# A change to a kernel

A Trainium2 kernel in raw Bass. Each change is traced through the code before it is run; then its result is given, and at the end why.

## The inputs

From the reference program:

~~~python
kernel_name = 'mk_conv_seq_d1_conv_nchw256_db4037'
_drawn_inputs = setup_inputs
def setup_inputs(seed: int = 0):
    np.random.seed(seed)
    _w = jnp.asarray
    def _rec_inputs():
        import jax
        import jax.numpy as jnp
        _gk = jax.random.key(seed)
        x = -7.109e-05 + 0.9999 * jax.random.normal(jax.random.fold_in(_gk, 1), (16, 256, 128, 128), jnp.float32)
        return x
    x = _rec_inputs()
    def _L0_conv_setup():
        import jax, jax.numpy as jnp
        import numpy as np
        EPS = 1e-12
        NUM_CLASSES = 80
        def _l2_normalize(x, axis):
            n = jnp.sqrt(jnp.sum(x * x, axis=axis, keepdims=True))
            return x / jnp.maximum(n, EPS)
        key = jax.random.key(seed)
        k1, k2, k3, k4 = jax.random.split(key, 4)
        B, C, H, W = (16, 256, 128, 128)
        N = NUM_CLASSES
        features = jax.random.normal(k1, (B, C, H, W), dtype=jnp.float32)
        centroids = jax.random.normal(k2, (N, C), dtype=jnp.float32)
        fc_w = jax.random.normal(k3, (C, C, 1, 1), dtype=jnp.float32) * 0.02
        fc_b = jax.random.normal(k4, (C,), dtype=jnp.float32) * 0.01
        return {'features': features, 'centroids': centroids, 'fc_w': fc_w, 'fc_b': fc_b}
    _L0_conv_all = _L0_conv_setup()
    _L0_conv_in = {k: v for k, v in _L0_conv_all.items() if k in ('centroids', 'fc_w', 'fc_b', )}
    del _L0_conv_all
    return {
        "x": x,
        "L0_conv_centroids": _L0_conv_in["centroids"],
        "L0_conv_fc_w": _L0_conv_in["fc_w"],
        "L0_conv_fc_b": _L0_conv_in["fc_b"],
    }
def setup_inputs(seed=0):
    import zlib
    import numpy as np
    out = dict(_drawn_inputs(seed))
    spreads = {}
    factors = {}
    for name, (base, spread) in spreads.items():
        noise = np.random.default_rng([zlib.crc32(name.encode()), seed]).standard_normal(out[name].shape)
        drawn = base * np.exp(spread * noise) if base else spread * noise
        out[name] = jnp.asarray(drawn.astype(out[name].dtype))
    for name, factor in factors.items():
        out[name] = (out[name] * factor).astype(out[name].dtype)
    return out
~~~

## The kernel

This version passes the check below.

~~~python
from contextlib import ExitStack
import concourse.bass as bass
from concourse import mybir
FP32 = mybir.dt.float32
FP32R = mybir.dt.float32r
BF16 = mybir.dt.bfloat16
I32 = mybir.dt.int32
U32 = mybir.dt.uint32
ALU = mybir.AluOpType
ACT = mybir.ActivationFunctionType
AX_X = mybir.AxisListType.X
EPS = 1e-12
def centre_smoothing_conv_kernel(nc, x, centroids, fc_w, fc_b, out):
    B, C, H, W = x.shape
    N = centroids.shape[0]
    O = fc_w.shape[0]
    P = 128
    KC = C // P
    OC = O // P
    PIX = 512
    T = PIX // P
    BLOCKS = H * W // PIX
    U = 4
    GROUPS = BLOCKS // U
    CX = C + 2
    TOTAL = B * BLOCKS
    GATHER = BLOCKS
    BLEND = BLOCKS + 2
    CONV = BLOCKS + 3
    STORE = BLOCKS + 4
    RING = BLOCKS + 4
    RING_GROUPS = RING // U
    x_v = x.rearrange("b (k p) h w -> b p k (h w)", p=P)
    out_v = out.rearrange("b (k p) h w -> b p k (h w)", p=P)
    table = nc.dram_tensor("centre_table", [N, C], FP32, kind="Internal").ap()
    ctx = ExitStack()
    with ctx:
        def sb(name, shape, dt=FP32):
            return ctx.enter_context(nc.sbuf_tensor(name, shape, dt))
        def pb(name, shape, dt=FP32):
            return ctx.enter_context(nc.psum_tensor(name, shape, dt))
        def sem(name):
            return ctx.enter_context(nc.semaphore(name))
        image = sb("image", [P, RING, T, C])
        index = sb("index", [P, RING, T], U32)
        stage = sb("stage", [P, 2, KC, PIX])
        x_hi = sb("x_hi", [P, T, CX], FP32R)
        x_lo = sb("x_lo", [P, T, C], FP32R)
        mask = sb("mask", [P, T, N], FP32R)
        tied = sb("tied", [P, T, N], BF16)
        rank = sb("rank", [P, T, N], BF16)
        order = sb("order", [P, T, N], BF16)
        best = sb("best", [P, T])
        best_rank = sb("best_rank", [P, T])
        rows = sb("rows", [P, U, T], U32)
        blend = sb("blend", [P, U, T, C])
        square = sb("square", [P, T, C], BF16)
        distance = sb("distance", [P, 2, T])
        alpha = sb("alpha", [P, 2, T])
        y_hi = sb("y_hi", [P, KC, PIX], FP32R)
        y_lo = sb("y_lo", [P, KC, PIX], FP32R)
        result = sb("result", [P, 2, OC, PIX])
        centre = sb("centre", [N, C])
        count = sb("count", [N, 2])
        class_t = sb("class_t", [P, KC, N])
        w_hi = sb("w_hi", [P, KC, O], FP32R)
        w_lo = sb("w_lo", [P, KC, O], FP32R)
        bias = sb("bias", [P, OC])
        ident = sb("ident", [P, P])
        norm = sb("norm", [N, 6])
        cent_in = blend[0:N, 0, 0, :]
        cent_sq = blend[0:N, 1, 0, :]
        w_in = blend[:, 2, 0:KC, :]
        order_i = blend[:, 3].rearrange("p t c -> p (t c)")[:, 0:T * N].bitcast(I32)
        xt_ps = pb("xt_ps", [P, T, C])
        yt_ps = pb("yt_ps", [P, KC, PIX])
        conv_ps = pb("conv_ps", [P, OC, PIX])
        sim_ps = pb("sim_ps", [P, T, N])
        sum_bank = pb("sum_bank", [P, PIX])
        sum_ps = sum_bank[0:N, 0:CX]
        s_const = sem("s_const")
        s_in = sem("s_in")
        s_setup_act = sem("s_setup_act")
        s_setup_dve = sem("s_setup_dve")
        s_setup_pe = sem("s_setup_pe")
        s_load = [sem(f"s_load{n}") for n in range(2)]
        s_gather = [sem(f"s_gather{n}") for n in range(U)]
        s_store = [sem(f"s_store{n}") for n in range(2)]
        s_table = sem("s_table")
        s_rows = [sem(f"s_rows{n}") for n in range(2)]
        s_sim = sem("s_sim")
        s_xt = sem("s_xt")
        s_best = sem("s_best")
        s_mask = sem("s_mask")
        s_index = sem("s_index")
        s_kept = sem("s_kept")
        s_hi = sem("s_hi")
        s_lo = sem("s_lo")
        s_sum = sem("s_sum")
        s_cchain = sem("s_cchain")
        s_centre = sem("s_centre")
        s_delta = sem("s_delta")
        s_dist = sem("s_dist")
        s_alpha = sem("s_alpha")
        s_y = sem("s_y")
        s_yt = sem("s_yt")
        s_y_hi = sem("s_y_hi")
        s_y_lo = sem("s_y_lo")
        s_conv = sem("s_conv")
        s_result = sem("s_result")
        block = ctx.enter_context(nc.Block())
        def done(n, each=1):
            return (n + 1) * each
        def landed(n):
            return (n + 1) * 16
        def behind(b, j, u, lag):
            least = lambda v, low: v if isinstance(v, int) else low
            return least(b, 2) * BLOCKS + least(j, 1) * U + u >= lag
        def live(b, j, u, lag):
            if not isinstance(b, int):
                return True
            if isinstance(j, int):
                return 0 <= b * BLOCKS + j * U + u - lag < TOTAL
            if b == 0:
                return lag < U
            return b < B or lag >= BLOCKS
        def schedule(eng, step):
            def group(b, j):
                for u in range(U):
                    step(b, j, u)
            def image_steps(b):
                group(b, 0)
                with eng.Fori(1, GROUPS) as j:
                    group(b, j)
            image_steps(0)
            image_steps(1)
            with eng.Fori(2, B) as b:
                image_steps(b)
            image_steps(B)
            group(B, GROUPS)
        def nth(b, j, u):
            return b * BLOCKS + j * U + u
        def ring_group(b, j, ahead=0):
            return (b * GROUPS + j + ahead) % RING_GROUPS
        def blend_place(b, j, u):
            return ring_group(b, j) * U + u + 2 if u < 2 else ring_group(b, j, 1) * U + u - 2
        @block.sync
        def _(sp):
            sp.dma_start(cent_in, centroids).then_inc(s_in, 16)
            sp.dma_start(w_in, fc_w.rearrange("(k p) c h w -> p k (c h w)", p=P)).then_inc(s_in, 16)
            sp.dma_start(bias[:, :], fc_b.rearrange("(k p) -> p k", p=P),
                         allow_slow_non_contiguous=True).then_inc(s_in, 16)
            def step(b, j, u):
                i = nth(b, j, u)
                if live(b, j, u, 0):
                    if behind(b, j, u, 2):
                        sp.wait_ge(s_xt, done(i - 2))
                    sp.dma_start(stage[:, u % 2], x_v[b, :, :, bass.ds((j * U + u) * PIX, PIX)]).then_inc(s_load[u % 2], 16)
                if live(b, j, u, STORE):
                    n = i - STORE
                    b2, j2 = (b - 2, GROUPS - 1) if isinstance(j, int) and j == 0 else (b - 1, j - 1)
                    sp.wait_ge(s_result, done(n, OC))
                    sp.dma_start(out_v[b2, :, :, bass.ds((j2 * U + u) * PIX, PIX)], result[:, u % 2]
                                 ).then_inc(s_store[u % 2], 16)
            schedule(sp, step)
            for slot in range(2):
                sp.wait_ge(s_store[slot], landed(TOTAL // 2 - 1))
        @block.gpsimd
        def _(pool):
            nc.gpsimd.memset(ident[:, :], 0.0).then_inc(s_const, 1)
            pool.wait_ge(s_const, 1)
            nc.gpsimd.affine_select(out=ident[:, :], in_=ident[:, :], compare_op=ALU.not_equal, fill=1.0, base=0,
                                    pattern=[[-1, P]], channel_multiplier=1).then_inc(s_const, 1)
            nc.gpsimd.iota(order_i, pattern=[[0, T], [-1, N]], base=N, channel_multiplier=0).then_inc(s_const, 1)
            pool.wait_ge(s_const, 3)
            nc.gpsimd.tensor_copy(order[:, :, :].rearrange("p t n -> p (t n)"), order_i).then_inc(s_const, 1)
            nc.gpsimd.memset(x_hi[:, :, C:CX].bitcast(FP32), 1.0).then_inc(s_const, 1)
            def step(b, j, u):
                if not live(b, j, u, GATHER):
                    return
                n = nth(b, j, u) - GATHER
                fresh = isinstance(j, int) and j == 0 and u == 0
                if behind(b, j, u, GATHER + U):
                    pool.wait_ge(s_gather[u], landed(T * (b * GROUPS + j - GROUPS) - 1))
                    pool.wait_ge(s_yt, done(n - U, KC))
                if fresh and behind(b, j, u, GATHER + 1):
                    pool.wait_ge(s_gather[U - 1], landed(T * GROUPS * (b - 1) - 1))
                pool.wait_ge(s_index, done(n))
                kept = index[:, bass.ds(ring_group(b, j, 1) * U + u, 1)].rearrange("p a t -> p (a t)")
                nc.gpsimd.tensor_copy(rows[:, u, 0:T // 2], kept[:, 0:T // 2]).then_inc(s_rows[0], 1)
                if fresh:
                    pool.wait_ge(s_const, 5)
                    pool.wait_ge(s_centre, b)
                    pool.dma_start(table, centre[:, :]).then_inc(s_table, 16)
                    pool.wait_ge(s_table, landed(b - 1))
                nc.gpsimd.tensor_copy(rows[:, u, T // 2:T], kept[:, T // 2:T]).then_inc(s_rows[1], 1)
                pool.wait_ge(s_const, 5)
                pool.wait_ge(s_rows[0], done(n))
                pool.wait_ge(s_rows[1], done(n))
                for t in range(T):
                    pool.indirect_dma_start(blend[:, u, t, :], None, table,
                                            bass.IndirectOffsetOnAxis(rows[:, u, t:t + 1], 0)
                                            ).then_inc(s_gather[u], 16)
            schedule(pool, step)
        @block.scalar
        def _(act):
            act.wait_ge(s_in, 48)
            nc.scalar.activation(cent_sq, cent_in, ACT.Square, accum_out=norm[:, 0:1]).then_inc(s_setup_act, 1)
            act.wait_ge(s_setup_act, 1)
            nc.scalar.activation(norm[:, 1:2], norm[:, 0:1], ACT.Sqrt).then_inc(s_setup_act, 1)
            nc.scalar.activation(norm[:, 4:5], norm[:, 0:1], ACT.Exp, scale=-1.0)
            for k in range(KC):
                act.wait_ge(s_setup_pe, k + 1)
                nc.scalar.activation(w_hi[:, k, :], conv_ps[:, k, 0:O], ACT.Copy).then_inc(s_setup_act, 1)
            def step(b, j, u):
                i = nth(b, j, u)
                if live(b, j, u, STORE):
                    n = i - STORE
                    if behind(b, j, u, STORE + 2):
                        act.wait_ge(s_store[u % 2], landed((b * GROUPS + j) * 2 + u // 2 - STORE // 2 - 1))
                    for o in range(OC):
                        act.wait_ge(s_conv, done(n, OC) - OC + o + 1)
                        nc.scalar.activation(result[:, u % 2, o], conv_ps[:, o], ACT.Relu,
                                             bias=bias[:, o:o + 1]).then_inc(s_result, 1)
                if live(b, j, u, CONV):
                    n = i - CONV
                    if behind(b, j, u, CONV + 1):
                        act.wait_ge(s_conv, done(n - 1, OC))
                    for k in range(KC):
                        act.wait_ge(s_yt, done(n, KC) - KC + k + 1)
                        nc.scalar.activation(y_hi[:, k], yt_ps[:, k], ACT.Copy).then_inc(s_y_hi, 1)
                if live(b, j, u, BLEND):
                    n = i - BLEND
                    act.wait_ge(s_delta, done(n))
                    for t in range(T):
                        nc.scalar.activation(square[:, t], blend[:, (u + 2) % U, t], ACT.Square,
                                             accum_out=distance[:, u % 2, t:t + 1]).then_inc(s_dist, 1)
                    act.wait_ge(s_dist, done(n, T))
                    if behind(b, j, u, BLEND + 2):
                        act.wait_ge(s_y, done(n - 2))
                    nc.scalar.activation(alpha[:, u % 2], distance[:, u % 2], ACT.Exp, scale=-1.0 / C).then_inc(s_alpha, 1)
                if live(b, j, u, 0):
                    act.wait_ge(s_xt, done(i))
                    if behind(b, j, u, RING):
                        act.wait_ge(s_y, done(i - RING))
                    nc.scalar.activation(image[:, bass.ds(ring_group(b, j) * U + u, 1)].rearrange("p a t c -> p (a t) c"),
                                         xt_ps[:, :, :], ACT.Copy).then_inc(s_kept, 1)
                    if behind(b, j, u, 1):
                        act.wait_ge(s_sum, done(i - 1))
                    nc.scalar.activation(x_hi[:, :, 0:C], xt_ps[:, :, :], ACT.Copy).then_inc(s_hi, 1)
            schedule(act, step)
        @block.vector
        def _(dve):
            squared, root, r, s = (norm[:, n:n + 1] for n in range(4))
            steps = [0]
            def then(ins):
                steps[0] += 1
                ins.then_inc(s_setup_dve, 1)
                dve.wait_ge(s_setup_dve, steps[0])
            dve.wait_ge(s_setup_act, 2)
            then(nc.vector.tensor_scalar(root, root, EPS, None, ALU.max))
            then(nc.vector.reciprocal(r, root))
            then(nc.vector.tensor_tensor(s, squared, r, ALU.mult))
            then(nc.vector.tensor_tensor(s, s, root, ALU.add))
            then(nc.vector.tensor_scalar(s, s, 0.5, EPS, ALU.mult, ALU.max))
            then(nc.vector.reciprocal(r, s))
            then(nc.vector.tensor_scalar(cent_sq, cent_in, r, None, ALU.mult))
            dve.wait_ge(s_setup_pe, KC + 1)
            then(nc.vector.tensor_copy(class_t[:, :, :], sim_ps[:, 0:KC, :]))
            for k in range(KC):
                dve.wait_ge(s_setup_act, 3 + k)
                then(nc.vector.tensor_tensor(w_lo[:, k, :], conv_ps[:, k, 0:O], w_hi[:, k, :].bitcast(FP32),
                                             ALU.subtract))
            dve.wait_ge(s_const, 5)
            def per_class(v):
                return v.unsqueeze(2).to_broadcast([P, T, N])
            def blended(b, j, u):
                return image[:, bass.ds(blend_place(b, j, u), 1)].rearrange("p a t c -> p (a t) c")
            def step(b, j, u):
                i = nth(b, j, u)
                if live(b, j, u, 1):
                    dve.wait_ge(s_hi, done(i - 1))
                    if behind(b, j, u, 2):
                        dve.wait_ge(s_sum, done(i - 2))
                    nc.vector.tensor_tensor(x_lo[:, :, :], xt_ps[:, :, :], x_hi[:, :, 0:C].bitcast(FP32),
                                            ALU.subtract).then_inc(s_lo, 1)
                if live(b, j, u, BLEND):
                    n = i - BLEND
                    slot = (u + 2) % U
                    dve.wait_ge(s_gather[slot], landed(T * ((b * GROUPS + j) - RING_GROUPS + (u + 2) // U + 1) - 1))
                    dve.wait_ge(s_kept, done(n))
                    nc.vector.tensor_tensor(blend[:, slot], blend[:, slot], blended(b, j, u), ALU.subtract).then_inc(s_delta, 1)
                if live(b, j, u, CONV):
                    n = i - CONV
                    if behind(b, j, u, CONV + 1):
                        dve.wait_ge(s_conv, done(n - 1, OC))
                    for k in range(KC):
                        dve.wait_ge(s_y_hi, done(n, KC) - KC + k + 1)
                        nc.vector.tensor_tensor(y_lo[:, k], yt_ps[:, k], y_hi[:, k].bitcast(FP32),
                                                ALU.subtract).then_inc(s_y_lo, 1)
                if isinstance(j, int) and j == 0 and u == 0 and live(b, j, u, 1):
                    dve.wait_ge(s_sum, done(i - 1))
                    nc.vector.tensor_scalar(count[:, 0:1], sum_ps[:, C:C + 1], 1.0, None, ALU.max).then_inc(s_cchain, 1)
                    dve.wait_ge(s_cchain, b * 2 - 1)
                    nc.vector.reciprocal(count[:, 1:2], count[:, 0:1]).then_inc(s_cchain, 1)
                    dve.wait_ge(s_cchain, b * 2)
                    if behind(b, j, u, BLOCKS + 1):
                        dve.wait_ge(s_table, landed(b - 2))
                    nc.vector.tensor_scalar(centre[:, :], sum_ps[:, 0:C], count[:, 1:2], None, ALU.mult).then_inc(s_centre, 1)
                if live(b, j, u, 0):
                    dve.wait_ge(s_sim, done(i))
                    nc.vector.reduce_max(best[:, :], sim_ps[:, :, :], AX_X).then_inc(s_best, 1)
                    dve.wait_ge(s_best, done(i, 4) - 3)
                    nc.vector.tensor_tensor(tied[:, :, :], sim_ps[:, :, :], per_class(best[:, :]), ALU.is_equal).then_inc(s_best, 1)
                    dve.wait_ge(s_best, done(i, 4) - 2)
                    nc.vector.tensor_tensor(rank[:, :, :], tied[:, :, :], order[:, :, :], ALU.mult).then_inc(s_best, 1)
                    dve.wait_ge(s_best, done(i, 4) - 1)
                    nc.vector.reduce_max(best_rank[:, :], rank[:, :, :], AX_X).then_inc(s_best, 1)
                    dve.wait_ge(s_best, done(i, 4))
                    if behind(b, j, u, 1):
                        dve.wait_ge(s_sum, done(i - 1))
                    nc.vector.tensor_tensor(mask[:, :, :], order[:, :, :], per_class(best_rank[:, :]), ALU.is_equal).then_inc(s_mask, 1)
                    if behind(b, j, u, RING):
                        dve.wait_ge(s_rows[1], done(i - RING))
                    nc.vector.tensor_scalar(index[:, bass.ds(ring_group(b, j) * U + u, 1)].rearrange("p a t -> p (a t)"),
                                            best_rank[:, :], -1.0, float(N), ALU.mult, ALU.add).then_inc(s_index, 1)
                if live(b, j, u, BLEND):
                    n = i - BLEND
                    slot = (u + 2) % U
                    dve.wait_ge(s_alpha, done(n))
                    place = blended(b, j, u)
                    for t in range(T):
                        last = nc.vector.scalar_tensor_tensor(blend[:, slot, t], blend[:, slot, t], alpha[:, u % 2, t:t + 1],
                                                              place[:, t], ALU.mult, ALU.add)
                    last.then_inc(s_y, 1)
            schedule(dve, step)
        @block.tensor
        def _(pe):
            pe.wait_ge(s_in, 48)
            pe.wait_ge(s_const, 5)
            for k in range(KC):
                for o in range(OC):
                    last = nc.tensor.transpose(conv_ps[:, k, o * P:(o + 1) * P], w_in[:, o, k * P:(k + 1) * P], ident[:, :])
                last.then_inc(s_setup_pe, 1)
            pe.wait_ge(s_setup_dve, 7)
            for k in range(KC):
                last = nc.tensor.transpose(sim_ps[:, k, :], cent_sq[:, k * P:(k + 1) * P], ident[0:N, 0:N])
            last.then_inc(s_setup_pe, 1)
            pe.wait_ge(s_setup_act, 4)
            pe.wait_ge(s_setup_dve, 10)
            def add_to_sums(n, first):
                pe.wait_ge(s_mask, done(n))
                pe.wait_ge(s_lo, done(n))
                for t in range(T):
                    nc.tensor.matmul(sum_ps, mask[:, t, :], x_hi[:, t, :], start=(first and t == 0), stop=False,
                                     skip_group_check=True)
                    last = nc.tensor.matmul(sum_ps[:, 0:C], mask[:, t, :], x_lo[:, t, :], start=False, stop=False,
                                            skip_group_check=True)
                last.then_inc(s_sum, 1)
            def step(b, j, u):
                i = nth(b, j, u)
                if live(b, j, u, CONV):
                    n = i - CONV
                    pe.wait_ge(s_y, done(n))
                    if behind(b, j, u, CONV + 1):
                        pe.wait_ge(s_y_lo, done(n - 1, KC))
                    for k in range(KC):
                        for t in range(T):
                            last = nc.tensor.transpose(yt_ps[:, k, t * P:(t + 1) * P], blend[:, (u + 1) % U, t, k * P:(k + 1) * P],
                                                       ident[:, :])
                        last.then_inc(s_yt, 1)
                if live(b, j, u, 0):
                    pe.wait_ge(s_load[u % 2], landed((b * GROUPS + j) * 2 + u // 2))
                    if behind(b, j, u, 1):
                        pe.wait_ge(s_best, done(i - 1, 4) - 2)
                    for t in range(T):
                        for k in range(KC):
                            last = nc.tensor.matmul(sim_ps[:, t, :], stage[:, u % 2, k, t * P:(t + 1) * P], class_t[:, k, :],
                                                    start=(k == 0), stop=(k == KC - 1))
                    last.then_inc(s_sim, 1)
                if live(b, j, u, 1):
                    first = isinstance(j, int) and j == 0 and u == 1
                    if first and behind(b, j, u, BLOCKS):
                        pe.wait_ge(s_centre, b)
                    add_to_sums(i - 1, first)
                if live(b, j, u, 0):
                    if behind(b, j, u, 1):
                        pe.wait_ge(s_lo, done(i - 1))
                    for t in range(T):
                        for k in range(KC):
                            last = nc.tensor.transpose(xt_ps[:, t, k * P:(k + 1) * P], stage[:, u % 2, k, t * P:(t + 1) * P],
                                                       ident[:, :])
                    last.then_inc(s_xt, 1)
                if live(b, j, u, CONV):
                    n = i - CONV
                    if behind(b, j, u, CONV + 1):
                        pe.wait_ge(s_result, done(n - 1, OC))
                    for k in range(KC):
                        pe.wait_ge(s_y_hi, done(n, KC) - KC + k + 1)
                        for o in range(OC):
                            for w in (w_hi, w_lo):
                                nc.tensor.matmul(conv_ps[:, o], w[:, k, o * P:(o + 1) * P], y_hi[:, k],
                                                 start=(k == 0 and w is w_hi), stop=False)
                    for k in range(KC):
                        pe.wait_ge(s_y_lo, done(n, KC) - KC + k + 1)
                        for o in range(OC):
                            last = nc.tensor.matmul(conv_ps[:, o], w_hi[:, k, o * P:(o + 1) * P], y_lo[:, k],
                                                    start=False, stop=(k == KC - 1))
                            if k == KC - 1:
                                last.then_inc(s_conv, 1)
            schedule(pe, step)
_INS = ["x", "L0_conv_centroids", "L0_conv_fc_w", "L0_conv_fc_b"]
def kernel(**inputs):
    import numpy as _np
    import concourse.bacc as _bacc
    from concourse import mybir as _mybir
    from concourse.bass_utils import run_bass_kernel_spmd as _run
    nc = _bacc.Bacc("TRN2", target_bir_lowering=False, num_devices=1)
    arrays, args = {}, []
    for name in _INS:
        a = _np.ascontiguousarray(inputs[name])
        arrays[f"in_{name}_dram"] = a
        args.append(nc.dram_tensor(f"in_{name}_dram", a.shape, _mybir.dt.from_np(a.dtype), kind="ExternalInput").ap())
    shape = inputs["x"].shape
    out_shape = (shape[0], inputs["L0_conv_fc_w"].shape[0], shape[2], shape[3])
    args.append(nc.dram_tensor("out_0_dram", out_shape, _mybir.dt.float32, kind="ExternalOutput").ap())
    centre_smoothing_conv_kernel(nc, *args)
    r = _run(nc, [arrays], core_ids=[0])
    return r.results[0]["out_0_dram"]
~~~

## The check

Each version is built for the chip and then run in the instruction-level simulator with its race detector on. The run must end, and the outputs must be finite and agree with the reference within bounds. A version can fail by a data race, a semaphore race, a deadlock, NaN or inf, wrong values, a read of memory that it has not written, or a refusal by the build. The simulator fills memory that was never written with NaN and refuses most reads of bytes that still belong to an earlier tile.

## Change 1, to the kernel above

~~~diff
--- before.py
+++ after.py
@@ -24,6 +24,7 @@
     GROUPS = BLOCKS // U
     CX = C + 2
     TOTAL = B * BLOCKS
+    ROWS = BLOCKS - 1
     GATHER = BLOCKS
     BLEND = BLOCKS + 2
     CONV = BLOCKS + 3
@@ -83,11 +84,11 @@
         s_setup_act = sem("s_setup_act")
         s_setup_dve = sem("s_setup_dve")
         s_setup_pe = sem("s_setup_pe")
-        s_load = [sem(f"s_load{n}") for n in range(2)]
+        s_load = [sem(f"s_load{n}") for n in range(U)]
         s_gather = [sem(f"s_gather{n}") for n in range(U)]
         s_store = [sem(f"s_store{n}") for n in range(2)]
         s_table = sem("s_table")
-        s_rows = [sem(f"s_rows{n}") for n in range(2)]
+        s_rows = sem("s_rows")
         s_sim = sem("s_sim")
         s_xt = sem("s_xt")
         s_best = sem("s_best")
@@ -140,10 +141,30 @@
             group(B, GROUPS)
         def nth(b, j, u):
             return b * BLOCKS + j * U + u
+        def alone(b, j, u):
+            return live(b, j, u, 0) and not live(b, j, u, CONV)
+        def first_image(b):
+            return isinstance(b, int) and b == 0
+        def stage_of(b, u):
+            if first_image(b) and u >= 2:
+                return blend[:, u].rearrange("p t c -> p (t c)").rearrange("p (k n) -> p k n", k=KC)
+            return stage[:, u % 2]
+        def xt_of(b, j, u):
+            if alone(b, j, u) and u % 2:
+                return yt_ps[:, :, :].rearrange("p k n -> p (k n)").rearrange("p (t c) -> p t c", t=T)
+            return xt_ps[:, :, :]
+        def before(b, j, u):
+            if u:
+                return b, j, u - 1
+            if isinstance(j, int) and j == 0:
+                return (b - 1 if isinstance(b, int) else b), GROUPS - 1, U - 1
+            return b, (j - 1 if isinstance(j, int) else j), U - 1
         def ring_group(b, j, ahead=0):
             return (b * GROUPS + j + ahead) % RING_GROUPS
         def blend_place(b, j, u):
             return ring_group(b, j) * U + u + 2 if u < 2 else ring_group(b, j, 1) * U + u - 2
+        def rows_place(b, j, u):
+            return ring_group(b, j, 1) * U + u + 1 if u + 1 < U else ring_group(b, j, 2) * U
         @block.sync
         def _(sp):
             sp.dma_start(cent_in, centroids).then_inc(s_in, 16)
@@ -153,9 +174,13 @@
             def step(b, j, u):
                 i = nth(b, j, u)
                 if live(b, j, u, 0):
-                    if behind(b, j, u, 2):
-                        sp.wait_ge(s_xt, done(i - 2))
-                    sp.dma_start(stage[:, u % 2], x_v[b, :, :, bass.ds((j * U + u) * PIX, PIX)]).then_inc(s_load[u % 2], 16)
+                    lag = U if first_image(b) else 2
+                    if behind(b, j, u, lag):
+                        sp.wait_ge(s_xt, done(i - lag))
+                    elif u >= 2:
+                        sp.wait_ge(s_const, 5)
+                        sp.wait_ge(s_setup_pe, KC)
+                    sp.dma_start(stage_of(b, u), x_v[b, :, :, bass.ds((j * U + u) * PIX, PIX)]).then_inc(s_load[u], 16)
                 if live(b, j, u, STORE):
                     n = i - STORE
                     b2, j2 = (b - 2, GROUPS - 1) if isinstance(j, int) and j == 0 else (b - 1, j - 1)
@@ -185,18 +210,15 @@
                     pool.wait_ge(s_yt, done(n - U, KC))
                 if fresh and behind(b, j, u, GATHER + 1):
                     pool.wait_ge(s_gather[U - 1], landed(T * GROUPS * (b - 1) - 1))
-                pool.wait_ge(s_index, done(n))
-                kept = index[:, bass.ds(ring_group(b, j, 1) * U + u, 1)].rearrange("p a t -> p (a t)")
-                nc.gpsimd.tensor_copy(rows[:, u, 0:T // 2], kept[:, 0:T // 2]).then_inc(s_rows[0], 1)
+                if not behind(b, j, u, GATHER + U) and u >= 2:
+                    pool.wait_ge(s_xt, done(BLOCKS - U + u))
                 if fresh:
                     pool.wait_ge(s_const, 5)
                     pool.wait_ge(s_centre, b)
                     pool.dma_start(table, centre[:, :]).then_inc(s_table, 16)
                     pool.wait_ge(s_table, landed(b - 1))
-                nc.gpsimd.tensor_copy(rows[:, u, T // 2:T], kept[:, T // 2:T]).then_inc(s_rows[1], 1)
                 pool.wait_ge(s_const, 5)
-                pool.wait_ge(s_rows[0], done(n))
-                pool.wait_ge(s_rows[1], done(n))
+                pool.wait_ge(s_rows, done(n))
                 for t in range(T):
                     pool.indirect_dma_start(blend[:, u, t, :], None, table,
                                             bass.IndirectOffsetOnAxis(rows[:, u, t:t + 1], 0)
@@ -241,13 +263,21 @@
                     nc.scalar.activation(alpha[:, u % 2], distance[:, u % 2], ACT.Exp, scale=-1.0 / C).then_inc(s_alpha, 1)
                 if live(b, j, u, 0):
                     act.wait_ge(s_xt, done(i))
+                    if behind(b, j, u, 1):
+                        act.wait_ge(s_sum, done(i - 1))
+                    nc.scalar.activation(x_hi[:, :, 0:C], xt_of(b, j, u), ACT.Copy).then_inc(s_hi, 1)
                     if behind(b, j, u, RING):
                         act.wait_ge(s_y, done(i - RING))
                     nc.scalar.activation(image[:, bass.ds(ring_group(b, j) * U + u, 1)].rearrange("p a t c -> p (a t) c"),
-                                         xt_ps[:, :, :], ACT.Copy).then_inc(s_kept, 1)
-                    if behind(b, j, u, 1):
-                        act.wait_ge(s_sum, done(i - 1))
-                    nc.scalar.activation(x_hi[:, :, 0:C], xt_ps[:, :, :], ACT.Copy).then_inc(s_hi, 1)
+                                         xt_of(b, j, u), ACT.Copy).then_inc(s_kept, 1)
+                if live(b, j, u, ROWS):
+                    n = i - ROWS
+                    slot = (u + 1) % U
+                    if behind(b, j, u, ROWS + U):
+                        act.wait_ge(s_gather[slot], landed(T * ((b * GROUPS + j) - GROUPS + (u + 1) // U) - 1))
+                    act.wait_ge(s_index, done(n))
+                    nc.scalar.activation(rows[:, slot], index[:, bass.ds(rows_place(b, j, u), 1)].rearrange("p a t -> p (a t)"),
+                                         ACT.Copy).then_inc(s_rows, 1)
             schedule(act, step)
         @block.vector
         def _(dve):
@@ -282,7 +312,7 @@
                     dve.wait_ge(s_hi, done(i - 1))
                     if behind(b, j, u, 2):
                         dve.wait_ge(s_sum, done(i - 2))
-                    nc.vector.tensor_tensor(x_lo[:, :, :], xt_ps[:, :, :], x_hi[:, :, 0:C].bitcast(FP32),
+                    nc.vector.tensor_tensor(x_lo[:, :, :], xt_of(*before(b, j, u)), x_hi[:, :, 0:C].bitcast(FP32),
                                             ALU.subtract).then_inc(s_lo, 1)
                 if live(b, j, u, BLEND):
                     n = i - BLEND
@@ -321,7 +351,7 @@
                         dve.wait_ge(s_sum, done(i - 1))
                     nc.vector.tensor_tensor(mask[:, :, :], order[:, :, :], per_class(best_rank[:, :]), ALU.is_equal).then_inc(s_mask, 1)
                     if behind(b, j, u, RING):
-                        dve.wait_ge(s_rows[1], done(i - RING))
+                        dve.wait_ge(s_rows, done(i - RING))
                     nc.vector.tensor_scalar(index[:, bass.ds(ring_group(b, j) * U + u, 1)].rearrange("p a t -> p (a t)"),
                                             best_rank[:, :], -1.0, float(N), ALU.mult, ALU.add).then_inc(s_index, 1)
                 if live(b, j, u, BLEND):
@@ -364,18 +394,21 @@
                     pe.wait_ge(s_y, done(n))
                     if behind(b, j, u, CONV + 1):
                         pe.wait_ge(s_y_lo, done(n - 1, KC))
+                    else:
+                        pe.wait_ge(s_lo, done(i - 2))
+                        pe.wait_ge(s_kept, done(i - 2))
                     for k in range(KC):
                         for t in range(T):
                             last = nc.tensor.transpose(yt_ps[:, k, t * P:(t + 1) * P], blend[:, (u + 1) % U, t, k * P:(k + 1) * P],
                                                        ident[:, :])
                         last.then_inc(s_yt, 1)
                 if live(b, j, u, 0):
-                    pe.wait_ge(s_load[u % 2], landed((b * GROUPS + j) * 2 + u // 2))
+                    pe.wait_ge(s_load[u], landed(b * GROUPS + j))
                     if behind(b, j, u, 1):
                         pe.wait_ge(s_best, done(i - 1, 4) - 2)
                     for t in range(T):
                         for k in range(KC):
-                            last = nc.tensor.matmul(sim_ps[:, t, :], stage[:, u % 2, k, t * P:(t + 1) * P], class_t[:, k, :],
+                            last = nc.tensor.matmul(sim_ps[:, t, :], stage_of(b, u)[:, k, t * P:(t + 1) * P], class_t[:, k, :],
                                                     start=(k == 0), stop=(k == KC - 1))
                     last.then_inc(s_sim, 1)
                 if live(b, j, u, 1):
@@ -384,11 +417,13 @@
                         pe.wait_ge(s_centre, b)
                     add_to_sums(i - 1, first)
                 if live(b, j, u, 0):
-                    if behind(b, j, u, 1):
-                        pe.wait_ge(s_lo, done(i - 1))
+                    lag = 2 if alone(b, j, u) else 1
+                    if behind(b, j, u, lag):
+                        pe.wait_ge(s_lo, done(i - lag))
+                        pe.wait_ge(s_kept, done(i - lag))
                     for t in range(T):
                         for k in range(KC):
-                            last = nc.tensor.transpose(xt_ps[:, t, k * P:(k + 1) * P], stage[:, u % 2, k, t * P:(t + 1) * P],
+                            last = nc.tensor.transpose(xt_of(b, j, u)[:, t, k * P:(k + 1) * P], stage_of(b, u)[:, k, t * P:(t + 1) * P],
                                                        ident[:, :])
                     last.then_inc(s_xt, 1)
                 if live(b, j, u, CONV):
~~~

### Trace

1. The hunks in order.
 - `ROWS = BLOCKS - 1`, which is 31.
 - `s_load` becomes four semaphores and `s_rows` becomes one.
 - New helpers: `alone`, `first_image`, `stage_of` (blend slots 2 and 3 as staging), `xt_of` (yt_ps as a second transpose target), `before`, `rows_place`.
 - Sync loads use `stage_of`, a lag of 4 in image 0, and `s_load[u]`.
 - Pool loses both `tensor_copy` instructions into `rows` and its `s_index` wait. It gains an `s_xt` wait for u >= 2 and waits `s_rows >= done(n)`.
 - ScalarE copies x_hi first and image second, then has a new step that writes `rows`.
 - VectorE reads `xt_of(*before(...))` and waits on the single `s_rows`.
 - PE waits on `s_load[u]`, and gains `s_lo` and `s_kept` waits around yt_ps and xt_ps.

2. Constants: B=16, BLOCKS=32, U=4, GROUPS=8, TOTAL=512, RING=36, RING_GROUPS=9, GATHER=32, BLEND=34, CONV=35, STORE=36. `live`, `behind` and `schedule` are not in the diff.

3. Staging views. `blend[:, u]` holds T*C = 1024 fp32 per partition, and KC*PIX = 1024, so the shape fits. Setup shares these bytes: `w_in` is in slot 2 and `order_i` in slot 3. The first loads at i=2 and i=3 take the `elif` branch and wait `s_const` 5 and `s_setup_pe` KC. PE has then read w_in and Pool has read order_i, so that hazard closes.

4. Later use of the staging. In image 0, i=6 waits `s_xt >= 3`, so the transpose of i=2 is done. PE's matmuls for the same block come earlier in its program order, and matmuls complete in order. Gathers into slots 2 and 3 at n=2 and n=3 wait `s_xt >= done(30)` and `done(31)`. Image 1 loads `stage[:, 0]` at i=32 after `s_xt >= 31`, which covers i=28 and i=30. These are closed by the `s_xt` waits.

5. Load counts. `s_load[u]` receives one increment of 16 per group, and PE waits `landed(b*8 + j)`. At b=1, j=0 that is 144, the ninth load of that u. The counts agree.

6. Alternating PSUM targets. For b=0 and symbolic j, `live(..., CONV)` gives 35 < 4, false, so blocks are alone and odd u use yt_ps. At b=1, j=0, blocks 32 to 34 are alone and block 35 is not. `before(1, 0, 0)` gives (0, 7, 3), which is alone and odd, hence yt_ps, matching what PE wrote. The first CONV transpose at i=35 waits `s_lo` and `s_kept` for done(33), the last block held in yt_ps. This closes.

7. Order of the ScalarE copies. x_hi is now copied first and increments `s_hi`; the image copy of the same xt banks follows. VectorE waits `s_hi >= done(i-1)` and reads the same banks, so a ScalarE read and a VectorE read of one bank can overlap. Previously `s_hi` came after both copies. The Trainium skill's PSUM page says ScalarE-read against VectorE-read on one bank and quadrant raises a collision on silicon. No bytes are changed by two reads, so whether the detector treats this pair as a race is open. It stays a suspicion.

8. Who writes `rows` now? Only the ScalarE step does: `if live(b, j, u, ROWS)`, `n = i - ROWS`, `slot = (u + 1) % U`. The source place for n=0 at i=31 (j=7, u=3) is `rows_place` = ring_group(0, 7, 2)*4 = (9 % 9)*4 = 0, the right index slot. An ACT copy from U32 to U32 of values below 80 is exact in fp32.

9. Does the step at i=31 exist? Block 31 is b=0, j=7, u=3, inside `with eng.Fori(1, GROUPS) as j`, so j is not an int. `live` skips the integer arm and reaches `if b == 0: return lag < U`. With lag = 31 this is 31 < 4, false. No ScalarE instruction is emitted there, and the row copy for n=0 is absent from the program.

10. Next trips. At b=1, j=0, u=0: 32-31 = 1 lies within range, so n=1 is copied to slot 1 and `s_rows` becomes 1. Blocks 33 and 34 copy n=2 and n=3 to slots 2 and 3. Block 35 (u=3) copies n=4 to slot 0. That last one has `behind(b, j, u, 35)` true and waits `s_gather[0] >= landed(4*(8-8+1)-1)` = landed(3) = 64, which are the four gathers of n=0.

11. Pool's first trip is b=1, j=0, u=0, n=0. It waits `s_centre >= 1`, writes the table, then waits `s_rows >= done(0)` = 1. ScalarE's copy for n=1 meets that value. Pool then issues indirect DMAs with offsets `rows[:, 0, t:t+1]`.

12. Has slot 0 of `rows` been written by then? The copy for n=0 is missing, and the copy for n=4 waits for these very gathers. `rows` is its own allocation, with no alias in setup and no memset. So on every schedule the offsets are never-written bytes; under the simulator's fill they also cannot be meaningful rows of an 80-row table. This is a read of unwritten memory, possibly followed by an out-of-bounds address.

13. Does the rest of the chain matter? In images 1 to 15 the step is live, so `s_rows` stays one behind the block count. Pool's wait for n is met by the copy of n+1, whose own wait is on gather n-3, so the middle trips do not stall.

14. The last image. At b=16, j=0, n runs 481 to 484. For b=16 with symbolic j, `return b < B or lag >= BLOCKS` gives 16 < 16 or 31 >= 32, false, so n=485 to 511 are never copied. Total increments are 484. Pool at n=484 waits for 485, which never arrives. This is a certain hang if the run gets that far, but it comes more than 480 blocks after step 12.

15. Weighing. The missing `rows` copy at i=31 is certain and is met at block 32, in image 1. The hang at b=16 follows from the same guard and is met much later. The shared-bank reads of step 7 would come earlier, but they depend on the detector rejecting two reads. The forecast is that the first gather reads row offsets that were never written.

Verdict before the run: it reads memory that it has not written, or goes out of bounds (chance of passing: 3 in 100).

### Result

The version failed with a data race.

~~~text
PsumBankConflict: PSUM bank conflict (core 0): DVE READ(xt_ps) and the earlier Activation READ(xt_ps) both use PSUM bank 0, partitions 0-31, and nothing orders them: the earlier instruction is Activation instruction #7 and engine DVE is only synchronized with Activation instructions through #6.
Prior Instruction I-1091 : ACT Activation out=[dt.float32@image_set:[[36864, 128], [1, 1024]]] in=[dt.float32@xt_ps_set:[[1024, 128], [1, 1024]], 0, 1, 0] func=ActivationFunctionType.Copy  update:S[s_kept]++1
Current Instruction I-2304 : DVE TensorTensor wait:S[s_hi]>=1 out=[dt.float32r@x_lo_set:[[1024, 128], [1, 1024]]] in=[dt.float32@xt_ps_set:[[1024, 128], [1, 1024]], dt.float32@x_hi_set:[[1032, 128], [258, 4], [1, 256]]] op=AluOpType.subtract  update:S[s_lo]++1
  Fil
~~~

## Trying a fix

Step 7 found it: I-1091, the `s_kept` image copy and Activation instruction #7, reads `xt_ps`; I-2304 waits only `s_hi` 1, hence synchronized through #6. VectorE must wait `s_kept` too. Steps 9 and 14 name a separate certain fault, the `ROWS` guard; lag BLOCKS mends it.

~~~diff
--- before.py
+++ after.py
@@ -25,5 +25,5 @@
     CX = C + 2
     TOTAL = B * BLOCKS
-    ROWS = BLOCKS - 1
+    ROWS = BLOCKS
     GATHER = BLOCKS
     BLEND = BLOCKS + 2
@@ -165,5 +165,5 @@
             return ring_group(b, j) * U + u + 2 if u < 2 else ring_group(b, j, 1) * U + u - 2
         def rows_place(b, j, u):
-            return ring_group(b, j, 1) * U + u + 1 if u + 1 < U else ring_group(b, j, 2) * U
+            return ring_group(b, j, 1) * U + u
         @block.sync
         def _(sp):
@@ -273,7 +273,7 @@
                 if live(b, j, u, ROWS):
                     n = i - ROWS
-                    slot = (u + 1) % U
+                    slot = u
                     if behind(b, j, u, ROWS + U):
-                        act.wait_ge(s_gather[slot], landed(T * ((b * GROUPS + j) - GROUPS + (u + 1) // U) - 1))
+                        act.wait_ge(s_gather[slot], landed(T * (b * GROUPS + j - GROUPS) - 1))
                     act.wait_ge(s_index, done(n))
                     nc.scalar.activation(rows[:, slot], index[:, bass.ds(rows_place(b, j, u), 1)].rearrange("p a t -> p (a t)"),
@@ -311,4 +311,5 @@
                 if live(b, j, u, 1):
                     dve.wait_ge(s_hi, done(i - 1))
+                    dve.wait_ge(s_kept, done(i - 1))
                     if behind(b, j, u, 2):
                         dve.wait_ge(s_sum, done(i - 2))
~~~

Waiting `s_kept` puts VectorE's read behind both ScalarE reads, for `xt_ps` and `yt_ps` alike. With lag 32 the row copies cover n=0 to 511, matching Pool. The copy for n waits for gather n-4, which needs only earlier steps, so no cycle appears. The `s_y` wait before an image copy is also met earlier. The remaining risk is a hidden conflict in the alternating targets or the borrowed staging; tracing found none. Chance of passing: 85 in 100.

The patched version passed the check.

The run confirms that the `s_kept` wait and lag 32 pass together (not run on a chip); neither was tested alone. The conflict is cured, but `x_lo` no longer overlaps the image copy, and each row copy comes a block later than intended. "VectorE must wait `s_kept` too" is too strong: image copy first would also serve. The PE's two `s_kept` waits are now redundant, since `s_lo` follows `s_kept`.

## Why change 1 failed

The Trainium skill's PSUM page decides it: two engines on one bank and quadrant collide, two reads included. Before the change the image copy came first, so `s_hi` followed both reads. On a chip overlapping reads raise `PSUM_COLLISION`, status 1004, and mostly return wrong data.

Second fault: with symbolic `j`, `live` needs a lag below U or at least BLOCKS to match the real range; 31 is neither.

The trace in hindsight. Step 7 found the exact pair but left it open: "No bytes are changed by two reads, so whether the detector treats this pair as a race is open." The rule it had just cited settles the chip side, and the check failed the version on two reads.

Step 15 then ranked the pair below the row copy because it "depend[s] on the detector rejecting two reads". It is met at i=1, whereas the missing copy is met at block 32.

The second fault still recounts correctly, but no run showed it, since the check of change 1 stopped earlier. The patched version removes it: with `ROWS = BLOCKS` the copy for n=0 falls at block 32, in the group where `j` is the integer 0, and image 16 passes `lag >= BLOCKS`, so all 512 copies are made.

To carry over. When a change reorders two reads of one PSUM tile on an engine, check which of them carries the semaphore another engine waits on before touching that bank. Treat an unordered read by ScalarE against a read by VectorE on one bank and quadrant as a conflict.
